# A change to a kernel

A Trainium2 kernel in raw Bass. Each change is traced through the code before it is run; then its result is given, and at the end why.

## The inputs

The reference program's inputs, by name, type and shape:

~~~text
L0_attn_x: float32 [2, 1024, 128]
L0_attn_wq: float32 [128, 128]
L0_attn_bq: float32 [128]
L0_attn_wk: float32 [128, 128]
L0_attn_bk: float32 [128]
L0_attn_wv: float32 [128, 128]
L0_attn_bv: float32 [128]
L0_attn_wo: float32 [128, 128]
L0_attn_bo: float32 [128]
L0_ffn_w1_w: float32 [512, 128]
L0_ffn_w1_s: float32 [512]
L0_ffn_w2_w: float32 [512, 128]
L0_ffn_w2_s: float32 [512]
L0_ffn_h1_w: float32 [512, 512]
L0_ffn_h1_s: float32 [512]
L0_ffn_h2_w: float32 [512, 512]
L0_ffn_h2_s: float32 [512]
L0_ffn_w3_w: float32 [128, 512]
L0_ffn_w3_s: float32 [128]
~~~

## The kernel

This version passes the check below. Parts that the changes do not touch are left out, as marked.

~~~python
from contextlib import ExitStack
import concourse.bass as bass
from concourse import mybir
ALU = mybir.AluOpType
ACT = mybir.ActivationFunctionType
AX = mybir.AxisListType
F32 = mybir.dt.float32
F32R = mybir.dt.float32r
BF16 = mybir.dt.bfloat16
P = 128
B, L, D = 2, 1024, 128
H, DH = 16, 8
HID = 512
TOK = B * L
SCALE = 1.0 / H ** 0.5
EPS = 1e-5
C = 512
NC_ = TOK // C
HG = 4
NG = H // HG
G_ALL = B * NG
QC = L // C
ARENA = 16512
U_ALL = G_ALL * QC
KT = L // P
PARTS = 3
HALVES = 2
ROWS = DH * HALVES * HALVES
TROWS = ROWS + 1
MROWS = TROWS + PARTS
GROUP = 64
PAIR = HG // 2
QT = C // P
TURNS = HG * QT
LEAD = 7
TSTEP = 5
PER = 4
STEPS = PER * KT
ITERS = U_ALL // PER
LOAD_INC = [16 * 6, 16 * 2]
STORE_INC = 16 * HALVES
MROW_INC = 32
MT = HID // P
TILES = C // P
ST_BANK = [0, 1, 7, 1]
MAX_BANK, PV_BANK, T_BANK = 2, 6, 7
JOB_BANKS = [0, 1, 6, 7]
WO_BANK, X1T_BANK, INEXACT_BANK = [2, 3, 6, 7], [5, 4, 6, 7], 4
GATE_BANK, GELU_BANK, W3_BANK = 0, 4, 0
SLICE = {"w1": 0, "w2": 1, "h1": 2, "h2": 2 + MT, "w3": 2 + 2 * MT}
SLICES = 3 + 2 * MT
WINDOWS = (2, 3, 4, 2)
FLAGGED = 8
ORDER = [("gate", 0), ("gate", 1), ("h1", 0), ("h1", 1), ("gate", 2), ("gate", 3)]
ORDER += [("h1", c) for c in (2, 3)] + [("h2", c) for c in range(NC_)]
RING = 4
MOVES = [(0, 0, 8), (1, 0, 6), (1, 6, 7), (1, 7, 8)]
MOVED = [16 * HG * ((u1 - u0 + QC - 1) // QC) for _, u0, u1 in MOVES]
PIECES = [(3, 0, 2), (3, 2, 4)]
JOBS = [("k", 0), ("k", 1), ("q", 0), ("q", 1), ("k", 2), ("k", 3), ("q", 2), ("q", 3)]
def head_of(t):
    return 2 * (t % 2) + t % TURNS // (2 * QT), t % TURNS // 2 % QT
def build(nc, xT, x, wqT, wkT, wvT, woT, bq, bk, bv, bo, w1T, w2T, h1T, h2T, w3T,
          w1s, w2s, h1s, h2s, w3s, k_dram, q_dram, den_dram, out):
    with ExitStack() as ctx:
        def sb(name, shape, dt=F32):
            return ctx.enter_context(nc.sbuf_tensor(name, shape, dt))
        def sem(name):
            return ctx.enter_context(nc.semaphore(name))
        arena = [sb(f"arena{n}", [P, PARTS * MT * TOK], BF16) for n in range(2)]
        xT_sb = sb("xT_sb", [P, TOK])
        xres = sb("xres", [P, TOK // P, D])
        wq_sb, wk_sb, wv_sb = (sb(f"w{n}_sb", [P, D]) for n in "qkv")
        wo_sb = wq_sb
# ... lines 75 to 79 left out
        bq_sb, bk_sb = sb("bq_sb", [P, 1]), sb("bk_sb", [P, 1])
        bv_bc, bo_bc, s3_bc = (sb(n, [P, D]) for n in ("bv_bc", "bo_bc", "s3_bc"))
        s_sb = {n: sb(f"{n}_sb", [P, MT]) for n in ("w1s", "w2s", "h1s", "h2s")}
        ident, ident_bf = sb("ident", [P, P]), sb("ident_bf", [P, P], BF16)
        hid = [a[:, :].rearrange("p (i m t) -> p i m t", i=PARTS, m=MT) for a in arena]
        qx = nc.alloc_sbuf_tensor_at("qx", [P, 2, QC, PAIR, C], F32R, offset=ARENA)
        kx = nc.alloc_sbuf_tensor_at("kx", [P, 2, PAIR, L], F32R, offset=ARENA + 2 * QC * PAIR * C * 4)
# ... lines 87 to 89 left out
        prt = sb("prt", [P, 2 * PARTS * TOK], BF16)
        high = prt[:, 0:4 * TOK].bitcast(F32).rearrange("p (n t) -> p n t", n=2)
        part = {n: (high[:, a], low[:, a]) for a, n in enumerate("qk")}
        den = prt[:, 0:2 * TOK].bitcast(F32)
        x1T = prt[:, 2 * TOK:5 * TOK].rearrange("p (i t) -> p i t", i=PARTS)
        gate = prt[:, 5 * TOK:6 * TOK].bitcast(F32).rearrange("p (s c) -> p s c", s=2)
        attn_c = xT_sb
# ... lines 97 to 105 left out
        hf = sb("hf", [P, RING, C])
        nonzero = hf[:, :, :].rearrange("p n c -> p (n c)").bitcast(BF16)\
# ... lines 108 to 116 left out
        ps = ctx.enter_context(nc.psum_tensor("ps", [P, 8, C], F32))
        ps_t = ps[:, T_BANK, :].bitcast(BF16)[:, 0:P]
        in_x = [sem(f"in_x{c}") for c in range(NC_)]
        in_k, in_q, in_v = sem("in_k"), sem("in_q"), sem("in_v")
        in_bk, in_bq = sem("in_bk"), sem("in_bq")
        in_mid = sem("in_mid")
        in_ffn = sem("in_ffn")
        zeros_set = sem("zeros_set")
        rows_set = sem("rows_set")
        ones_set = sem("ones_set")
        ident_ready = sem("ident_ready")
        job_done = sem("job_done")
        v_proj = sem("v_proj")
        split_high = sem("split_high")
        split_low = sem("split_low")
        v_ready = sem("v_ready")
        k_out = [sem(f"k_out{b}") for b in range(B)]
        q_out = [sem(f"q_out{c}") for c in range(NC_)]
        rows_in = [[sem(f"rows_in{s}{c}") for c in range(QC)] for s in range(2)]
# ... lines 136 to 143 left out
        scores = sem("scores")
        exp_done = sem("exp_done")
# ... lines 146 to 184 left out
        def _(sp):
            xT_c = xT.rearrange("p (c t) -> c p t", c=NC_)
            sp.dma_start(xT_sb[:, 0:C], xT_c[0]).then_inc(in_x[0], 16)
            sp.dma_start(bk_sb[:], bk).then_inc(in_bk, 16)
            sp.dma_start(xT_sb[:, C:2 * C], xT_c[1]).then_inc(in_x[1], 16)
            sp.dma_start(bq_sb[:], bq).then_inc(in_bq, 16)
            sp.dma_start(wv_sb[:], wvT).then_inc(in_v, 16)
            for c in range(2, NC_):
                sp.dma_start(xT_sb[:, c * C:(c + 1) * C], xT_c[c]).then_inc(in_x[c], 16)
            sp.dma_start(bv_bc[:], bv.partition_broadcast(P)).then_inc(in_v, 16)
            def store_k(b, j):
                sp.dma_start(k_dram[j, :, b * NG:(b + 1) * NG].rearrange("d g h t -> (g h) d t"),
                             part["k"][j][:, b * L:(b + 1) * L]).then_inc(k_out[b], 16)
            def store_q(c, i):
                b, qc = c // QC, c % QC
                sp.dma_start(q_dram[i, :, qc, b * NG:(b + 1) * NG].rearrange("d g h t -> (g h) d t"),
                             part["q"][i][:, c * C:(c + 1) * C]).then_inc(q_out[c], 16)
            def load_k(g, slot):
                for r in range(2):
                    for j in range(HALVES):
                        at = r * GROUP + j * HALVES * DH
                        src = k_dram[j, :, bass.ds(g, 1), r * PAIR:(r + 1) * PAIR].rearrange("d o h t -> o d (h t)")
                        sp.dma_start(kx[at:at + HALVES * DH, slot].bitcast(F32).rearrange("r h t -> r (h t)"),
                                     src.broadcast_to([HALVES, DH, PAIR * L])).then_inc(rows_in[slot][0], 16)
            def load_q(g, slot, qc):
                for r in range(2):
                    src = q_dram[:, :, qc, bass.ds(g, 1), r * PAIR:(r + 1) * PAIR]\
                        .rearrange("i d o h t -> o (i d) (h t)")
                    sp.dma_start(qx[r * GROUP:r * GROUP + ROWS, slot, qc].bitcast(F32).rearrange("r h t -> r (h t)"),
                                 src.broadcast_to([HALVES, HALVES * DH, PAIR * C])).then_inc(rows_in[slot][qc], 16)
            def load_rows(g, slot):
                load_k(g, slot)
                load_q(g, slot, 0)
                load_q(g, slot, 1)
            def load_max(i, w):
                slot, qc = w // QC % 2, w % QC
                sp.wait_ge(max_copied, i * PER + w + 1)
                for r in range(2):
                    sp.dma_start(qx[r * GROUP + TROWS:r * GROUP + MROWS, slot, qc].bitcast(F32)
                                 .rearrange("i h t -> i (h t)"),
                                 mT[PARTS * TURNS // 2 * r:PARTS * TURNS // 2 * (r + 1), w % 2, :])\
                      .then_inc(mrow_in[w % 2], 16)
            sp.wait_ge(split_high, 2)
            store_k(0, 0)
            sp.wait_ge(split_low, 2)
            store_k(0, 1)
            sp.wait_ge(split_high, 3)
            store_q(0, 0)
            sp.wait_ge(split_low, 3)
            store_q(0, 1)
            sp.wait_ge(k_out[0], STORE_INC)
            load_k(0, 0)
            sp.wait_ge(q_out[0], STORE_INC)
            load_q(0, 0, 0)
            sp.wait_ge(split_low, 4)
            for i in range(HALVES):
                store_q(1, i)
            sp.wait_ge(q_out[1], STORE_INC)
            load_q(0, 0, 1)
            load_rows(1, 1)
            load_max(0, 0)
            sp.wait_ge(split_low, 6)
            for j in range(HALVES):
                store_k(1, j)
            for c in range(QC):
                sp.wait_ge(split_low, 7 + c)
                for i in range(HALVES):
                    store_q(QC + c, i)
            sp.wait_ge(k_out[1], STORE_INC)
            for c in (2, 3):
                sp.wait_ge(q_out[c], STORE_INC)
            for dst, src in ((w_sb[:, SLICE["w1"], :], w1T), (w_sb[:, SLICE["w2"], :], w2T),
                             (w_sb[:, SLICE["h1"]:SLICE["h1"] + MT, :], h1T.rearrange("(k p) o -> p k o", p=P)),
                             (w_sb[:, SLICE["h2"]:SLICE["h2"] + MT, :], h2T.rearrange("(k p) o -> p k o", p=P)),
                             (w_sb[:, SLICE["w3"], :].rearrange("p (k o) -> p k o", k=MT),
                              w3T.rearrange("(k p) o -> p k o", p=P))):
                sp.dma_start(dst, src).then_inc(in_w, 16)
            with sp.Fori(0, ITERS - 1) as i:
                load_max(i, 1)
                load_max(i, 2)
                sp.wait_ge(scores, i * (STEPS * HG) + STEPS * HG // 2)
                load_rows(i * 2 + 2, 0)
                load_max(i, 3)
                load_max(i, 4)
                sp.wait_ge(scores, i * (STEPS * HG) + STEPS * HG)
                load_rows(i * 2 + 3, 1)
            sp.dma_start(xres[:], x.rearrange("(t p) d -> p t d", p=P)).then_inc(in_mid, 16)
            sp.dma_start(bo_bc[:], bo.partition_broadcast(P)).then_inc(in_mid, 16)
            sp.dma_start(wo_sb[:], woT).then_inc(in_mid, 16)
            for dst, src in ((s3_bc[:], w3s.partition_broadcast(P)),
                             (s_sb["w1s"][:], w1s), (s_sb["w2s"][:], w2s),
                             (s_sb["h1s"][:], h1s), (s_sb["h2s"][:], h2s)):
                sp.dma_start(dst, src).then_inc(in_ffn, 16)
            def gather(n):
                b, u0, u1 = MOVES[n]
                sp.wait_ge(unit_out, b * 8 + u1)
                for j in range(HG):
                    row = attn[32 * j + DH:32 * j + DH + 1, b * 8 + u0:b * 8 + u1, :]
                    sp.dma_start(den_c[n][32 * j:32 * j + 32, :],
                                 row.rearrange("o u c -> o (u c)").rearrange("o (x y) -> o x y", x=32))\
                      .then_inc(den_in[n], 16)
# ... lines 286 to 323 left out
            def store(n, c, t0, t1):
                sp.wait_ge(out_ready, n + 1)
                at = bass.ds(c * TILES + t0, t1 - t0)
                sp.dma_start(out_t[:, at, :], xres[:, at, :]).then_inc(out_in, 16)
# ... lines 328 to 333 left out
        def _(act):
            act.dma_start(wk_sb[:], wkT).then_inc(in_k, 16)
            act.dma_start(wq_sb[:], wqT).then_inc(in_q, 16)
            def warm(func):
                nc.scalar.activation(warmed[:], zeros[:, 0:1], func)
            act.wait_ge(zeros_set, 1)
            warm(ACT.Exp)
            act.wait_ge(in_bk, 16)
            for n, (name, c) in enumerate(JOBS):
                if n == 2:
                    act.wait_ge(in_bq, 16)
                act.wait_ge(job_done, n + 1)
                nc.scalar.activation(part[name][0][:, c * C:(c + 1) * C].bitcast(F32R), ps[:, JOB_BANKS[n % 4], :],
                                     ACT.Identity, bias=(bq_sb if name == "q" else bk_sb)[:, 0:1])\
                  .then_inc(split_high, 1)
            def exps(i, k, heads=range(HG)):
                for h in heads:
                    act.wait_ge(scores, i * (STEPS * HG) + k * HG + h + 1)
                    nc.scalar.activation(probs[:, k % 2, h, :], ps[:, ST_BANK[h], :], ACT.Exp,
                                         scale=SCALE).then_inc(exp_done, 1)
            attn_flat = arena[1][:, 0:2 * U_ALL * C].bitcast(F32)
            def copy_max(i, w):
                act.wait_ge(max_turned, i * PER + w + 1)
                nc.scalar.activation(mT[:, w % 2, :], ps_t, ACT.Copy).then_inc(max_copied, 1)
            def units(i, last):
                for k in range(STEPS):
                    if not (last and k == STEPS - 1):
                        exps(i, k + 1, (0, 1, 2))
                    if k % KT == KT - 1:
                        act.wait_ge(pv_done, i * STEPS + k + 1)
                        nc.scalar.activation(attn_flat[:, bass.ds(i * (PER * C) + k // KT * C, C)],
                                             ps[:, PV_BANK, :], ACT.Copy).then_inc(unit_out, 1)
                    if not (last and k == STEPS - 1):
                        exps(i, k + 1, (3,))
                    if k % KT == TSTEP and not (last and k // KT == PER - 1):
                        copy_max(i, k // KT + 1)
            copy_max(0, 0)
# ... lines 371 to 381 left out
                                         scale=s_sb["w1s"][:, m:m + 1]).then_inc(tile_act, 1)
# ... lines 383 to 393 left out
            def third(order, name, c, m):
                act.wait_ge(left1, order * MT + m + 1)
                nc.scalar.activation(hid[name == "h1"][:, 1, m, bass.ds(c * C, C)], hf[:, m % RING, :],
                                     ACT.Copy).then_inc(part2, 1)
# ... lines 398 to 427 left out
        def _(pool):
            nc.gpsimd.memset(zeros[:], 0.0).then_inc(zeros_set, 1)
            nc.gpsimd.memset(ones[:], 1.0).then_inc(ones_set, 1)
            none = zeros[:, 0:1].broadcast_to([P, C])
            nc.gpsimd.memset(ident[:], 1.0).then_inc(ident_ready, 1)
            pool.wait_ge(ident_ready, 1)
            nc.gpsimd.affine_select(out=ident[:], in_=ident[:], compare_op=ALU.is_equal, fill=0.0, base=0,
                                    pattern=[[-1, P]], channel_multiplier=1).then_inc(ident_ready, 1)
            pool.wait_ge(ident_ready, 2)
            nc.gpsimd.tensor_copy(ident_bf[:], ident[:]).then_inc(ident_ready, 1)
            pool.wait_ge(ident_ready, 3)
            for slot in range(2):
                for r in range(2):
                    at = slice(r * GROUP + ROWS, (r + 1) * GROUP)
                    nc.gpsimd.memset(kx[at, slot].bitcast(F32), 1.0).then_inc(ones_set, 1)
                    pool.wait_ge(ones_set, slot * 2 + r + 2)
            nc.gpsimd.memset(power[:], -0.5).then_inc(ones_set, 1)
            nc.gpsimd.memset(v_pad[:], 1.0).then_inc(ones_set, 1)
            nc.gpsimd.memset(mpart[:], 0.0).then_inc(ones_set, 1)
            pool.wait_ge(ones_set, 8)
            def stage_v(g, slot):
                nc.gpsimd.tensor_copy(
                    v_pad[:, slot, :, :, 0:DH],
                    v_sb[:, :, :, :].rearrange("p g k (h d) -> p (g k) h d", h=HG)[:, bass.ds(g * KT, KT), :, :]
                ).then_inc(v_staged, 1)
            def split_max(i, w):
                m, rest = (t.rearrange("p (r n) -> p r n", r=2) for t in (negmax[:, w % 2, :], mrest[:]))
                none = zeros[:, :].rearrange("p (r n) -> p r n", r=2)
                parts = mpart[:, w % 2, 0:PARTS * TURNS].rearrange("p (r i n) -> p i r n", r=2, i=PARTS)
                done = i * (3 * PER) + 3 * w
                pool.wait_ge(max_taken, i * (PER * TURNS) + w * TURNS + TURNS)
                nc.gpsimd.tensor_tensor(parts[:, 0], m, none, ALU.add).then_inc(msplit_step, 1)
                pool.wait_ge(msplit_step, done + 1)
                nc.gpsimd.tensor_tensor(rest, m, parts[:, 0], ALU.subtract).then_inc(msplit_step, 1)
                pool.wait_ge(msplit_step, done + 2)
                nc.gpsimd.tensor_tensor(parts[:, 1], rest, none, ALU.add).then_inc(msplit_step, 1)
                pool.wait_ge(msplit_step, done + 3)
                nc.gpsimd.tensor_tensor(parts[:, 2], rest, parts[:, 1], ALU.subtract).then_inc(max_split, 1)
            pool.wait_ge(v_ready, 2)
            stage_v(0, 0)
            stage_v(1, 1)
            split_max(0, 0)
            pool.wait_ge(v_ready, NC_)
            def split_w(n):
                w, first, second, third = w_sb[:, n, :], w_first[:, n, :], w_more[:, n, 0, :], w_more[:, n, 1, :]
                nc.gpsimd.tensor_tensor(first, w, none, ALU.add).then_inc(w_step, 1)
                pool.wait_ge(w_step, n * 4 + 1)
                nc.gpsimd.tensor_tensor(w_left[:], w, first, ALU.subtract).then_inc(w_step, 1)
                pool.wait_ge(w_step, n * 4 + 2)
                nc.gpsimd.tensor_tensor(second, w_left[:], none, ALU.add).then_inc(w_step, 1)
                pool.wait_ge(w_step, n * 4 + 3)
                nc.gpsimd.tensor_tensor(third, w_left[:], second, ALU.subtract).then_inc(w_step, 1)
                pool.wait_ge(w_step, n * 4 + 4)
# ... lines 481 to 496 left out
            def third_x1(c):
                pool.wait_ge(x1_split, 3 * c + 3)
                nc.gpsimd.tensor_tensor(x1T[:, 2, c * C:(c + 1) * C], xr[:, c % 2, :],
                                        x1T[:, 1, c * C:(c + 1) * C], ALU.subtract).then_inc(x1T_ready, 1)
# ... lines 501 to 541 left out
        def _(dve):
            def split(n):
                name, c = JOBS[n]
                at = slice(c * C, (c + 1) * C)
                dve.wait_ge(split_high, n + 1)
                nc.vector.scalar_tensor_tensor(
                    out=part[name][1][:, at].bitcast(F32R), in0=ps[:, JOB_BANKS[n % 4], :],
                    scalar=(bq_sb if name == "q" else bk_sb)[:, 0:1], in1=part[name][0][:, at],
                    op0=ALU.add, op1=ALU.subtract).then_inc(split_low, 1)
            for slot in range(2):
                for r in range(2):
                    at = slice(r * GROUP + ROWS, r * GROUP + TROWS)
                    nc.vector.memset(qx[at, slot].bitcast(F32), 0.0).then_inc(rows_set, 1)
            dve.wait_ge(in_bk, 16)
            dve.wait_ge(in_bq, 16)
            for n in range(4):
                split(n)
            dve.wait_ge(in_v, 32)
            for c in range(NC_):
                dve.wait_ge(v_proj, c + 1)
                b, k0 = c // (NC_ // B), (c % (NC_ // B)) * TILES
                nc.vector.tensor_tensor(
                    v_sb[:, b * NG:(b + 1) * NG, k0:k0 + TILES, :],
                    ps[:, MAX_BANK + c, :].rearrange("p (t g e) -> p g t e", t=TILES, g=NG),
                    bv_bc[:, :].rearrange("p (g e) -> p g e", g=NG).unsqueeze(2)
                    .broadcast_to([P, NG, TILES, HG * DH]),
                    ALU.add).then_inc(v_ready, 1)
            for n in range(4, len(JOBS)):
                split(n)
            def turn(i, t):
                dve.wait_ge(max_scores, i * (PER * TURNS) + t + 1)
                if t % TURNS == 0 and t >= 2 * TURNS:
                    dve.wait_ge(max_split, i * PER + t // TURNS - 1)
                bank = MAX_BANK + 2 * (t % 2)
                h, q = head_of(t)
                nc.vector.tensor_reduce(negmax[:, t // TURNS % 2, h * QT + q:h * QT + q + 1],
                                        ps[:, bank:bank + 2, :], AX.XY, ALU.max, negate=True)\
                  .then_inc(max_taken, 1)
# ... lines 580 to 585 left out
            def invert(n):
                dve.wait_ge(den_in[n], 64)
                nc.vector.reciprocal(den_c[n][:], den_c[n][:]).then_inc(den_ready, 1)
# ... lines 589 to 601 left out
            def flag(n0, n1):
                dve.wait_ge(w_step, 4 * n1)
                nc.vector.tensor_scalar(nonzero[:, 0:n1 - n0, :], w_more[:, n0:n1, 0, :], 0.0, None,
                                        ALU.not_equal).then_inc(flagged, 1)
# ... lines 606 to 635 left out
            def first_apply(c):
                if c == 0:
                    dve.wait_ge(v_staged, G_ALL)
                normalize(c, c % 2, x1[:, c * TILES:(c + 1) * TILES, :]).then_inc(x1_ready, 1)
# ... lines 640 to 715 left out
            def last_apply(n):
                c, t0, t1, bank, slot = pieces[n]
                normalize(n + NC_, slot, xres[:, c * TILES + t0:c * TILES + t1, :]).then_inc(out_ready, 1)
# ... lines 719 to 736 left out
            last_apply(4)
        @block.tensor
        def _(pe):
            for n, (name, c) in enumerate(JOBS):
                pe.wait_ge(in_x[c], 16)
                if n == 0:
                    pe.wait_ge(in_k, 16)
                if n == 2:
                    pe.wait_ge(in_q, 16)
                if n >= 4:
                    pe.wait_ge(split_low, n - 3)
                nc.tensor.matmul(ps[:, JOB_BANKS[n % 4], :], (wq_sb if name == "q" else wk_sb)[:],
                                 xT_sb[:, c * C:(c + 1) * C], start=True, stop=True).then_inc(job_done, 1)
                if n == 3:
                    pe.wait_ge(in_v, 32)
                    for c in range(NC_):
                        pe.wait_ge(in_x[c], 16)
                        for t in range(TILES):
                            ins = nc.tensor.matmul(ps[:, MAX_BANK + c, t * P:(t + 1) * P],
                                                   xT_sb[:, c * C + t * P:c * C + (t + 1) * P], wv_sb[:],
                                                   start=True, stop=True)
                        ins.then_inc(v_proj, 1)
            def turn(i, t, half):
                slot, qc, (h, q) = t // (QC * TURNS) % 2, t // TURNS % QC, head_of(t)
                at, h = slice(h // PAIR * GROUP, h // PAIR * GROUP + TROWS), h % PAIR
                if half == 0:
                    if t >= 2:
                        pe.wait_ge(max_taken, i * (PER * TURNS) + t - 1)
                    if t % TURNS == 0:
                        inc = LOAD_INC[qc]
                        pe.wait_ge(rows_in[slot][qc], i * inc + (t // (PER * TURNS) + 1) * inc)
                ins = nc.tensor.matmul(ps[:, MAX_BANK + 2 * (t % 2) + half, :],
                                       qx[at, slot, qc, h, q * P:(q + 1) * P],
                                       kx[at, slot, h, half * C:(half + 1) * C], start=True, stop=True)
                if half == 1:
                    ins.then_inc(max_scores, 1)
            def turn_max(i, w):
                pe.wait_ge(max_split, i * PER + w + 1)
                if w > 0:
                    pe.wait_ge(exp_done, i * (STEPS * HG) + ((w - 1) * KT + TSTEP + 1) * HG + 3)
                nc.tensor.transpose(ps_t, mpart[:, w % 2, :], ident_bf[:])\
                  .then_inc(max_turned, 1)
            def score(i, k, h, last=False):
                w, kt = k // KT, k % KT
                slot, qc = w // QC % 2, w % QC
                if k > 0 or h == 3:
                    pe.wait_ge(exp_done, i * (STEPS * HG) + k * HG + (1 - HG, 0, 3 - HG, 2)[h])
                if h == 2 and kt == TSTEP + 2 and not (last and w == PER - 1):
                    pe.wait_ge(max_copied, i * PER + w + 2)
                if kt == 0 and h == 0:
                    pe.wait_ge(mrow_in[w % 2], i * (PER // 2 * MROW_INC) + (w // 2 + 1) * MROW_INC)
                at = slice(h // PAIR * GROUP, h // PAIR * GROUP + MROWS)
                nc.tensor.matmul(ps[:, ST_BANK[h], :], kx[at, slot, h % PAIR, kt * P:(kt + 1) * P],
                                 qx[at, slot, qc, h % PAIR, :], start=True, stop=True)\
                  .then_inc(scores, 1)
            def product(i, k):
                w, kt = k // KT, k % KT
                if kt == 0 and w % QC == 0:
                    pe.wait_ge(v_staged, i * (PER // QC) + w // QC + 1)
                pe.wait_ge(exp_done, i * (STEPS * HG) + k * HG + HG)
                for h in range(HG):
                    ins = nc.tensor.matmul(ps[32 * h:32 * h + 32, PV_BANK, :], v_pad[:, w // QC, kt, h, :],
                                           probs[:, k % 2, h, :], start=(kt == 0), stop=(kt == KT - 1),
                                           tile_position=(0, 32 * h))
                ins.then_inc(pv_done, 1)
            def busy(n):
                for _ in range(n):
                    nc.tensor.matmul(ps[:, PV_BANK, :], part["k"][0][:, 0:P // 2].bitcast(BF16),
                                     part["k"][0][:, 0:C // 2].bitcast(BF16), start=True, stop=True)
            pe.wait_ge(v_ready, NC_)
            pe.wait_ge(split_low, len(JOBS))
            pe.wait_ge(rows_set, 4)
            pe.wait_ge(ones_set, 5)
            for t in range(TURNS + LEAD):
                turn(0, t, 0)
                turn(0, t, 1)
                busy(2)
                if t == TURNS + 2:
                    pe.wait_ge(ident_ready, 3)
                    turn_max(0, 0)
            busy(2)
            for h in range(HG):
                if h == 2:
                    pe.wait_ge(max_copied, 1)
                if h == 3:
                    busy(4)
                score(0, 0, h)
            busy(3)
            def out_proj(c):
                pe.wait_ge(chunk_normed, c + 1)
                if c == 0:
                    pe.wait_ge(in_mid, 48)
                    pe.wait_ge(max_taken, U_ALL * TURNS)
                if c == 2:
                    pe.wait_ge(unit_out, U_ALL)
                for t in range(TILES):
                    at = slice(c * C + t * P, c * C + (t + 1) * P)
                    ins = nc.tensor.matmul(ps[:, WO_BANK[c], t * P:(t + 1) * P], attn_c[:, at], wo_sb[:],
                                           start=True, stop=True)
                ins.then_inc(wo_done, 1)
# ... lines 837 to 850 left out
            BEHIND = {STEPS - 9: (out_proj, 0), STEPS - 8: (out_proj, 1),
                      STEPS - 7: (count, 0, FLAGGED), STEPS - 5: (count, FLAGGED, SLICES),
                      STEPS - 4: (turn_x1, 0), STEPS - 2: (turn_x1, 1)}
            def units(i, last):
                for k in range(STEPS):
                    more = not (last and k == STEPS - 1)
                    t = TURNS + LEAD + 2 * k
                    end = PER * TURNS if last else 2 * PER * TURNS
                    for h in (0, 1, 2):
                        if more:
                            score(i, k + 1, h, last)
                    product(i, k)
                    if t < end:
                        turn(i, t, 0)
                    if more:
                        score(i, k + 1, 3)
                    if t < end:
                        turn(i, t, 1)
                    if t + 1 < end:
                        turn(i, t + 1, 0)
                        turn(i, t + 1, 1)
                    if k % KT == TSTEP and not (last and k // KT == PER - 1):
                        turn_max(i, k // KT + 1)
                    if last and k in BEHIND:
                        stage, *of = BEHIND[k]
                        stage(*of)
# ... lines 877 to 882 left out
                def product(n, a, j, k, start, stop):
                    stationary, moving = operands(n, a, j, k)
                    return nc.tensor.matmul(dsts[n], stationary, moving, start=start, stop=stop)
# ... lines 886 to 899 left out
            def weight(a, n, cols):
                return w_first[:, n, cols] if a == 0 else w_more[:, n, a - 1, cols]
# ... lines 902 to 935 left out
            def h2_chunk(c):
                pe.wait_ge(hid_ready, c * MT + 5 * MT)
                for m in range(MT):
                    gelu_tile(c + 8, "h2", c, m)
# ... lines 940 to 956 left out
def kernel(L0_attn_x, L0_attn_wq, L0_attn_bq, L0_attn_wk, L0_attn_bk, L0_attn_wv, L0_attn_bv,
# ... lines 958 to 962 left out
    def columns(v, n):
        return np.ascontiguousarray(np.asarray(v).reshape(n, -1).T)
    def turned(w):
        return np.ascontiguousarray(np.asarray(w).T)
# ... lines 967 to 978 left out
    }
    nc = bacc.Bacc("TRN2", target_bir_lowering=False, num_devices=1)
    args = {n: nc.dram_tensor(f"in_{n}", a.shape, F32, kind="ExternalInput").ap() for n, a in arrays.items()}
    k_dram = nc.dram_tensor("parts_k", (HALVES, DH, G_ALL, HG, L), F32, kind="Internal").ap()
    q_dram = nc.dram_tensor("parts_q", (HALVES, DH, QC, G_ALL, HG, C), F32, kind="Internal").ap()
    den_dram = nc.dram_tensor("den", (B, HG, NG, L), F32, kind="Internal").ap()
    out = nc.dram_tensor("out", (TOK, D), F32, kind="ExternalOutput").ap()
    build(nc, k_dram=k_dram, q_dram=q_dram, den_dram=den_dram, out=out, **args)
# ... lines 987 to 989 left out
~~~

## The check

Each version is built for the chip and then run in the instruction-level simulator with its race detector on. The run must end, and the outputs must be finite and agree with the reference within bounds. A version can fail by a data race, a semaphore race, a deadlock, NaN or inf, wrong values, a read of memory that it has not written, or a refusal by the build. The simulator fills memory that was never written with NaN and refuses most reads of bytes that still belong to an earlier tile.

## Change 1, to the kernel above

~~~diff
--- before.py
+++ after.py
@@ -37,7 +37,7 @@
 PER = 4
 STEPS = PER * KT
 ITERS = U_ALL // PER
-LOAD_INC = [16 * 6, 16 * 2]
+LOAD_INC = [16 * 8, 16 * 4]
 STORE_INC = 16 * HALVES
 MROW_INC = 32
 MT = HID // P
@@ -45,6 +45,7 @@
 ST_BANK = [0, 1, 7, 1]
 MAX_BANK, PV_BANK, T_BANK = 2, 6, 7
 JOB_BANKS = [0, 1, 6, 7]
+HEADS = [1, 0, 2, 3]
 WO_BANK, X1T_BANK, INEXACT_BANK = [2, 3, 6, 7], [5, 4, 6, 7], 4
 GATE_BANK, GELU_BANK, W3_BANK = 0, 4, 0
 SLICE = {"w1": 0, "w2": 1, "h1": 2, "h2": 2 + MT, "w3": 2 + 2 * MT}
@@ -58,6 +59,8 @@
 MOVED = [16 * HG * ((u1 - u0 + QC - 1) // QC) for _, u0, u1 in MOVES]
 PIECES = [(3, 0, 2), (3, 2, 4)]
 JOBS = [("k", 0), ("k", 1), ("q", 0), ("q", 1), ("k", 2), ("k", 3), ("q", 2), ("q", 3)]
+EARLY = 4
+WARM, FILL = 9, 26
 def head_of(t):
     return 2 * (t % 2) + t % TURNS // (2 * QT), t % TURNS // 2 % QT
 def build(nc, xT, x, wqT, wkT, wvT, woT, bq, bk, bv, bo, w1T, w2T, h1T, h2T, w3T,
@@ -90,6 +93,7 @@
         prt = sb("prt", [P, 2 * PARTS * TOK], BF16)
         high = prt[:, 0:4 * TOK].bitcast(F32).rearrange("p (n t) -> p n t", n=2)
         part = {n: (high[:, a], low[:, a]) for a, n in enumerate("qk")}
+        proj = prt[:, 4 * TOK:6 * TOK].bitcast(F32).rearrange("p (n c) -> p n c", c=C)
         den = prt[:, 0:2 * TOK].bitcast(F32)
         x1T = prt[:, 2 * TOK:5 * TOK].rearrange("p (i t) -> p i t", i=PARTS)
         gate = prt[:, 5 * TOK:6 * TOK].bitcast(F32).rearrange("p (s c) -> p s c", s=2)
@@ -129,6 +133,10 @@
         v_proj = sem("v_proj")
         split_high = sem("split_high")
         split_low = sem("split_low")
+        proj_ready = sem("proj_ready")
+        split_late = sem("split_late")
+        warm_set = sem("warm_set")
+        k_first, q_first = sem("k_first"), sem("q_first")
         v_ready = sem("v_ready")
         k_out = [sem(f"k_out{b}") for b in range(B)]
         q_out = [sem(f"q_out{c}") for c in range(NC_)]
@@ -192,26 +200,30 @@
             for c in range(2, NC_):
                 sp.dma_start(xT_sb[:, c * C:(c + 1) * C], xT_c[c]).then_inc(in_x[c], 16)
             sp.dma_start(bv_bc[:], bv.partition_broadcast(P)).then_inc(in_v, 16)
-            def store_k(b, j):
-                sp.dma_start(k_dram[j, :, b * NG:(b + 1) * NG].rearrange("d g h t -> (g h) d t"),
-                             part["k"][j][:, b * L:(b + 1) * L]).then_inc(k_out[b], 16)
-            def store_q(c, i):
+            def store_k(b, j, g0, g1, done):
+                rows = slice(g0 * HG * DH, g1 * HG * DH)
+                sp.dma_start(k_dram[b * NG + g0:b * NG + g1, :, :, j].rearrange("g h d t -> (g h d) t"),
+                             part["k"][j][rows, b * L:(b + 1) * L]).then_inc(done, 16)
+            def store_q(c, i, g0, g1, done):
                 b, qc = c // QC, c % QC
-                sp.dma_start(q_dram[i, :, qc, b * NG:(b + 1) * NG].rearrange("d g h t -> (g h) d t"),
-                             part["q"][i][:, c * C:(c + 1) * C]).then_inc(q_out[c], 16)
+                rows = slice(g0 * HG * DH, g1 * HG * DH)
+                sp.dma_start(q_dram[i, qc, b * NG + g0:b * NG + g1].rearrange("g h d j t -> (g h d) j t"),
+                             part["q"][i][rows, c * C:(c + 1) * C].unsqueeze(1)
+                             .broadcast_to([(g1 - g0) * HG * DH, HALVES, C])).then_inc(done, 16)
             def load_k(g, slot):
                 for r in range(2):
-                    for j in range(HALVES):
-                        at = r * GROUP + j * HALVES * DH
-                        src = k_dram[j, :, bass.ds(g, 1), r * PAIR:(r + 1) * PAIR].rearrange("d o h t -> o d (h t)")
-                        sp.dma_start(kx[at:at + HALVES * DH, slot].bitcast(F32).rearrange("r h t -> r (h t)"),
-                                     src.broadcast_to([HALVES, DH, PAIR * L])).then_inc(rows_in[slot][0], 16)
+                    for i in range(HALVES):
+                        at = r * GROUP + i * HALVES * DH
+                        src = k_dram[bass.ds(g, 1), r * PAIR:(r + 1) * PAIR].rearrange("o h d j t -> (o d j) h t")
+                        sp.dma_start(kx[at:at + HALVES * DH, slot].bitcast(F32), src).then_inc(rows_in[slot][0], 16)
             def load_q(g, slot, qc):
                 for r in range(2):
-                    src = q_dram[:, :, qc, bass.ds(g, 1), r * PAIR:(r + 1) * PAIR]\
-                        .rearrange("i d o h t -> o (i d) (h t)")
-                    sp.dma_start(qx[r * GROUP:r * GROUP + ROWS, slot, qc].bitcast(F32).rearrange("r h t -> r (h t)"),
-                                 src.broadcast_to([HALVES, HALVES * DH, PAIR * C])).then_inc(rows_in[slot][qc], 16)
+                    for i in range(HALVES):
+                        at = r * GROUP + i * HALVES * DH
+                        src = q_dram[i, qc, bass.ds(g, 1), r * PAIR:(r + 1) * PAIR]\
+                            .rearrange("o h d j t -> (o d j) h t")
+                        sp.dma_start(qx[at:at + HALVES * DH, slot, qc].bitcast(F32), src)\
+                          .then_inc(rows_in[slot][qc], 16)
             def load_rows(g, slot):
                 load_k(g, slot)
                 load_q(g, slot, 0)
@@ -225,40 +237,48 @@
                                  mT[PARTS * TURNS // 2 * r:PARTS * TURNS // 2 * (r + 1), w % 2, :])\
                       .then_inc(mrow_in[w % 2], 16)
             sp.wait_ge(split_high, 2)
-            store_k(0, 0)
+            store_k(0, 0, 0, 1, k_first)
             sp.wait_ge(split_low, 2)
-            store_k(0, 1)
-            sp.wait_ge(split_high, 3)
-            store_q(0, 0)
-            sp.wait_ge(split_low, 3)
-            store_q(0, 1)
-            sp.wait_ge(k_out[0], STORE_INC)
+            store_k(0, 1, 0, 1, k_first)
+            sp.wait_ge(k_first, STORE_INC)
             load_k(0, 0)
-            sp.wait_ge(q_out[0], STORE_INC)
-            load_q(0, 0, 0)
             sp.wait_ge(split_low, 4)
             for i in range(HALVES):
-                store_q(1, i)
+                store_q(1, i, 0, NG, q_out[1])
+            for j in range(HALVES):
+                store_k(0, j, 1, NG, k_out[0])
+            for i in range(HALVES):
+                store_q(0, i, 1, NG, q_out[0])
             sp.wait_ge(q_out[1], STORE_INC)
             load_q(0, 0, 1)
+            sp.wait_ge(k_out[0], STORE_INC)
+            sp.wait_ge(q_out[0], STORE_INC)
             load_rows(1, 1)
-            load_max(0, 0)
-            sp.wait_ge(split_low, 6)
-            for j in range(HALVES):
-                store_k(1, j)
-            for c in range(QC):
-                sp.wait_ge(split_low, 7 + c)
-                for i in range(HALVES):
-                    store_q(QC + c, i)
-            sp.wait_ge(k_out[1], STORE_INC)
-            for c in (2, 3):
-                sp.wait_ge(q_out[c], STORE_INC)
             for dst, src in ((w_sb[:, SLICE["w1"], :], w1T), (w_sb[:, SLICE["w2"], :], w2T),
                              (w_sb[:, SLICE["h1"]:SLICE["h1"] + MT, :], h1T.rearrange("(k p) o -> p k o", p=P)),
                              (w_sb[:, SLICE["h2"]:SLICE["h2"] + MT, :], h2T.rearrange("(k p) o -> p k o", p=P)),
                              (w_sb[:, SLICE["w3"], :].rearrange("p (k o) -> p k o", k=MT),
                               w3T.rearrange("(k p) o -> p k o", p=P))):
                 sp.dma_start(dst, src).then_inc(in_w, 16)
+            load_max(0, 0)
+            sp.wait_ge(split_late, 2)
+            for j in range(HALVES):
+                store_k(1, j, 0, NG, k_out[1])
+            for c in range(QC):
+                sp.wait_ge(split_late, 3 + c)
+                for i in range(HALVES):
+                    store_q(QC + c, i, 0, NG, q_out[QC + c])
+            sp.wait_ge(job_done, len(JOBS))
+            sp.dma_start(xres[:], x.rearrange("(t p) d -> p t d", p=P)).then_inc(in_mid, 16)
+            sp.dma_start(bo_bc[:], bo.partition_broadcast(P)).then_inc(in_mid, 16)
+            sp.dma_start(wo_sb[:], woT).then_inc(in_mid, 16)
+            for dst, src in ((s3_bc[:], w3s.partition_broadcast(P)),
+                             (s_sb["w1s"][:], w1s), (s_sb["w2s"][:], w2s),
+                             (s_sb["h1s"][:], h1s), (s_sb["h2s"][:], h2s)):
+                sp.dma_start(dst, src).then_inc(in_ffn, 16)
+            sp.wait_ge(k_out[1], STORE_INC)
+            for c in (2, 3):
+                sp.wait_ge(q_out[c], STORE_INC)
             with sp.Fori(0, ITERS - 1) as i:
                 load_max(i, 1)
                 load_max(i, 2)
@@ -268,13 +288,6 @@
                 load_max(i, 4)
                 sp.wait_ge(scores, i * (STEPS * HG) + STEPS * HG)
                 load_rows(i * 2 + 3, 1)
-            sp.dma_start(xres[:], x.rearrange("(t p) d -> p t d", p=P)).then_inc(in_mid, 16)
-            sp.dma_start(bo_bc[:], bo.partition_broadcast(P)).then_inc(in_mid, 16)
-            sp.dma_start(wo_sb[:], woT).then_inc(in_mid, 16)
-            for dst, src in ((s3_bc[:], w3s.partition_broadcast(P)),
-                             (s_sb["w1s"][:], w1s), (s_sb["w2s"][:], w2s),
-                             (s_sb["h1s"][:], h1s), (s_sb["h2s"][:], h2s)):
-                sp.dma_start(dst, src).then_inc(in_ffn, 16)
             def gather(n):
                 b, u0, u1 = MOVES[n]
                 sp.wait_ge(unit_out, b * 8 + u1)
@@ -338,17 +351,41 @@
                 nc.scalar.activation(warmed[:], zeros[:, 0:1], func)
             act.wait_ge(zeros_set, 1)
             warm(ACT.Exp)
+            def bias(name):
+                return (bq_sb if name == "q" else bk_sb)[:, 0:1]
+            def store_q_first(i):
+                act.dma_start(q_dram[i, 0, 0:1].rearrange("g h d j t -> (g h d) j t"),
+                              part["q"][i][0:HG * DH, 0:C].unsqueeze(1).broadcast_to([HG * DH, HALVES, C]))\
+                   .then_inc(q_first, 16)
             act.wait_ge(in_bk, 16)
-            for n, (name, c) in enumerate(JOBS):
+            for n, (name, c) in enumerate(JOBS[:EARLY]):
                 if n == 2:
                     act.wait_ge(in_bq, 16)
                 act.wait_ge(job_done, n + 1)
-                nc.scalar.activation(part[name][0][:, c * C:(c + 1) * C].bitcast(F32R), ps[:, JOB_BANKS[n % 4], :],
-                                     ACT.Identity, bias=(bq_sb if name == "q" else bk_sb)[:, 0:1])\
-                  .then_inc(split_high, 1)
-            def exps(i, k, heads=range(HG)):
-                for h in heads:
-                    act.wait_ge(scores, i * (STEPS * HG) + k * HG + h + 1)
+                nc.scalar.activation(part[name][0][:, c * C:(c + 1) * C].bitcast(F32R), ps[:, JOB_BANKS[n], :],
+                                     ACT.Identity, bias=bias(name)).then_inc(split_high, 1)
+                if (name, c) == ("q", 0):
+                    act.wait_ge(split_high, n + 1)
+                    store_q_first(0)
+            act.wait_ge(split_low, 3)
+            store_q_first(1)
+            act.wait_ge(q_first, STORE_INC)
+            for r in range(2):
+                for i in range(HALVES):
+                    at = r * GROUP + i * HALVES * DH
+                    act.dma_start(qx[at:at + HALVES * DH, 0, 0].bitcast(F32),
+                                  q_dram[i, 0, 0, r * PAIR:(r + 1) * PAIR].rearrange("h d j t -> (d j) h t"))\
+                       .then_inc(rows_in[0][0], 16)
+            for n, (name, c) in enumerate(JOBS[EARLY:]):
+                act.wait_ge(job_done, EARLY + n + 1)
+                nc.scalar.activation(proj[:, n, :], ps[:, JOB_BANKS[n], :], ACT.Identity, bias=bias(name))\
+                  .then_inc(proj_ready, 1)
+                act.wait_ge(proj_ready, n + 1)
+                nc.scalar.activation(part[name][0][:, c * C:(c + 1) * C].bitcast(F32R), proj[:, n, :],
+                                     ACT.Copy).then_inc(split_high, 1)
+            def exps(i, k):
+                for n, h in enumerate(HEADS):
+                    act.wait_ge(scores, i * (STEPS * HG) + k * HG + n + 1)
                     nc.scalar.activation(probs[:, k % 2, h, :], ps[:, ST_BANK[h], :], ACT.Exp,
                                          scale=SCALE).then_inc(exp_done, 1)
             attn_flat = arena[1][:, 0:2 * U_ALL * C].bitcast(F32)
@@ -358,13 +395,11 @@
             def units(i, last):
                 for k in range(STEPS):
                     if not (last and k == STEPS - 1):
-                        exps(i, k + 1, (0, 1, 2))
+                        exps(i, k + 1)
                     if k % KT == KT - 1:
                         act.wait_ge(pv_done, i * STEPS + k + 1)
                         nc.scalar.activation(attn_flat[:, bass.ds(i * (PER * C) + k // KT * C, C)],
                                              ps[:, PV_BANK, :], ACT.Copy).then_inc(unit_out, 1)
-                    if not (last and k == STEPS - 1):
-                        exps(i, k + 1, (3,))
                     if k % KT == TSTEP and not (last and k // KT == PER - 1):
                         copy_max(i, k // KT + 1)
             copy_max(0, 0)
@@ -429,13 +464,7 @@
             nc.gpsimd.memset(zeros[:], 0.0).then_inc(zeros_set, 1)
             nc.gpsimd.memset(ones[:], 1.0).then_inc(ones_set, 1)
             none = zeros[:, 0:1].broadcast_to([P, C])
-            nc.gpsimd.memset(ident[:], 1.0).then_inc(ident_ready, 1)
-            pool.wait_ge(ident_ready, 1)
-            nc.gpsimd.affine_select(out=ident[:], in_=ident[:], compare_op=ALU.is_equal, fill=0.0, base=0,
-                                    pattern=[[-1, P]], channel_multiplier=1).then_inc(ident_ready, 1)
-            pool.wait_ge(ident_ready, 2)
-            nc.gpsimd.tensor_copy(ident_bf[:], ident[:]).then_inc(ident_ready, 1)
-            pool.wait_ge(ident_ready, 3)
+            pool.wait_ge(ones_set, 1)
             for slot in range(2):
                 for r in range(2):
                     at = slice(r * GROUP + ROWS, (r + 1) * GROUP)
@@ -445,6 +474,13 @@
             nc.gpsimd.memset(v_pad[:], 1.0).then_inc(ones_set, 1)
             nc.gpsimd.memset(mpart[:], 0.0).then_inc(ones_set, 1)
             pool.wait_ge(ones_set, 8)
+            nc.gpsimd.memset(ident[:], 1.0).then_inc(ident_ready, 1)
+            pool.wait_ge(ident_ready, 1)
+            nc.gpsimd.affine_select(out=ident[:], in_=ident[:], compare_op=ALU.is_equal, fill=0.0, base=0,
+                                    pattern=[[-1, P]], channel_multiplier=1).then_inc(ident_ready, 1)
+            pool.wait_ge(ident_ready, 2)
+            nc.gpsimd.tensor_copy(ident_bf[:], ident[:]).then_inc(ident_ready, 1)
+            pool.wait_ge(ident_ready, 3)
             def stage_v(g, slot):
                 nc.gpsimd.tensor_copy(
                     v_pad[:, slot, :, :, 0:DH],
@@ -466,6 +502,11 @@
             pool.wait_ge(v_ready, 2)
             stage_v(0, 0)
             stage_v(1, 1)
+            for n, (name, c) in enumerate(JOBS[EARLY:]):
+                at = slice(c * C, (c + 1) * C)
+                pool.wait_ge(split_high, EARLY + n + 1)
+                nc.gpsimd.tensor_tensor(part[name][1][:, at], proj[:, n, :], part[name][0][:, at],
+                                        ALU.subtract).then_inc(split_late, 1)
             split_max(0, 0)
             pool.wait_ge(v_ready, NC_)
             def split_w(n):
@@ -548,13 +589,15 @@
                     out=part[name][1][:, at].bitcast(F32R), in0=ps[:, JOB_BANKS[n % 4], :],
                     scalar=(bq_sb if name == "q" else bk_sb)[:, 0:1], in1=part[name][0][:, at],
                     op0=ALU.add, op1=ALU.subtract).then_inc(split_low, 1)
-            for slot in range(2):
+            def no_rows(slot):
                 for r in range(2):
                     at = slice(r * GROUP + ROWS, r * GROUP + TROWS)
                     nc.vector.memset(qx[at, slot].bitcast(F32), 0.0).then_inc(rows_set, 1)
+            nc.vector.memset(hf[:, 0, 0:C // 2], 0.0).then_inc(warm_set, 1)
+            no_rows(0)
             dve.wait_ge(in_bk, 16)
             dve.wait_ge(in_bq, 16)
-            for n in range(4):
+            for n in range(EARLY):
                 split(n)
             dve.wait_ge(in_v, 32)
             for c in range(NC_):
@@ -566,8 +609,7 @@
                     bv_bc[:, :].rearrange("p (g e) -> p g e", g=NG).unsqueeze(2)
                     .broadcast_to([P, NG, TILES, HG * DH]),
                     ALU.add).then_inc(v_ready, 1)
-            for n in range(4, len(JOBS)):
-                split(n)
+            no_rows(1)
             def turn(i, t):
                 dve.wait_ge(max_scores, i * (PER * TURNS) + t + 1)
                 if t % TURNS == 0 and t >= 2 * TURNS:
@@ -737,25 +779,34 @@
             last_apply(4)
         @block.tensor
         def _(pe):
-            for n, (name, c) in enumerate(JOBS):
+            def busy(n):
+                for _ in range(n):
+                    nc.tensor.matmul(ps[:, PV_BANK, :], nonzero[:, 0, 0:P], nonzero[:, 0, :], start=True, stop=True)
+            def job(n):
+                name, c = JOBS[n]
                 pe.wait_ge(in_x[c], 16)
-                if n == 0:
-                    pe.wait_ge(in_k, 16)
-                if n == 2:
-                    pe.wait_ge(in_q, 16)
-                if n >= 4:
-                    pe.wait_ge(split_low, n - 3)
+                if n >= EARLY:
+                    pe.wait_ge(split_low, n - EARLY + 1)
                 nc.tensor.matmul(ps[:, JOB_BANKS[n % 4], :], (wq_sb if name == "q" else wk_sb)[:],
                                  xT_sb[:, c * C:(c + 1) * C], start=True, stop=True).then_inc(job_done, 1)
-                if n == 3:
-                    pe.wait_ge(in_v, 32)
-                    for c in range(NC_):
-                        pe.wait_ge(in_x[c], 16)
-                        for t in range(TILES):
-                            ins = nc.tensor.matmul(ps[:, MAX_BANK + c, t * P:(t + 1) * P],
-                                                   xT_sb[:, c * C + t * P:c * C + (t + 1) * P], wv_sb[:],
-                                                   start=True, stop=True)
-                        ins.then_inc(v_proj, 1)
+            pe.wait_ge(warm_set, 1)
+            busy(WARM)
+            pe.wait_ge(in_k, 16)
+            job(0)
+            job(1)
+            pe.wait_ge(in_q, 16)
+            job(2)
+            job(3)
+            pe.wait_ge(in_v, 32)
+            for c in range(NC_):
+                pe.wait_ge(in_x[c], 16)
+                for t in range(TILES):
+                    ins = nc.tensor.matmul(ps[:, MAX_BANK + c, t * P:(t + 1) * P],
+                                           xT_sb[:, c * C + t * P:c * C + (t + 1) * P], wv_sb[:],
+                                           start=True, stop=True)
+                ins.then_inc(v_proj, 1)
+            pe.wait_ge(split_low, 3)
+            busy(FILL)
             def turn(i, t, half):
                 slot, qc, (h, q) = t // (QC * TURNS) % 2, t // TURNS % QC, head_of(t)
                 at, h = slice(h // PAIR * GROUP, h // PAIR * GROUP + TROWS), h % PAIR
@@ -780,10 +831,10 @@
                 w, kt = k // KT, k % KT
                 slot, qc = w // QC % 2, w % QC
                 if k > 0 or h == 3:
-                    pe.wait_ge(exp_done, i * (STEPS * HG) + k * HG + (1 - HG, 0, 3 - HG, 2)[h])
+                    pe.wait_ge(exp_done, i * (STEPS * HG) + k * HG + (2 - HG, 0, 3 - HG, 1)[h])
                 if h == 2 and kt == TSTEP + 2 and not (last and w == PER - 1):
                     pe.wait_ge(max_copied, i * PER + w + 2)
-                if kt == 0 and h == 0:
+                if kt == 0 and h == HEADS[0]:
                     pe.wait_ge(mrow_in[w % 2], i * (PER // 2 * MROW_INC) + (w // 2 + 1) * MROW_INC)
                 at = slice(h // PAIR * GROUP, h // PAIR * GROUP + MROWS)
                 nc.tensor.matmul(ps[:, ST_BANK[h], :], kx[at, slot, h % PAIR, kt * P:(kt + 1) * P],
@@ -793,35 +844,35 @@
                 w, kt = k // KT, k % KT
                 if kt == 0 and w % QC == 0:
                     pe.wait_ge(v_staged, i * (PER // QC) + w // QC + 1)
-                pe.wait_ge(exp_done, i * (STEPS * HG) + k * HG + HG)
+                pe.wait_ge(exp_done, i * (STEPS * HG) + k * HG + HG + (1 if kt == 0 else 0))
                 for h in range(HG):
                     ins = nc.tensor.matmul(ps[32 * h:32 * h + 32, PV_BANK, :], v_pad[:, w // QC, kt, h, :],
                                            probs[:, k % 2, h, :], start=(kt == 0), stop=(kt == KT - 1),
                                            tile_position=(0, 32 * h))
                 ins.then_inc(pv_done, 1)
-            def busy(n):
-                for _ in range(n):
-                    nc.tensor.matmul(ps[:, PV_BANK, :], part["k"][0][:, 0:P // 2].bitcast(BF16),
-                                     part["k"][0][:, 0:C // 2].bitcast(BF16), start=True, stop=True)
             pe.wait_ge(v_ready, NC_)
-            pe.wait_ge(split_low, len(JOBS))
-            pe.wait_ge(rows_set, 4)
-            pe.wait_ge(ones_set, 5)
+            pe.wait_ge(rows_set, 2)
+            pe.wait_ge(ones_set, 3)
             for t in range(TURNS + LEAD):
                 turn(0, t, 0)
                 turn(0, t, 1)
-                busy(2)
+                if t < 2 * EARLY:
+                    if t % 2 == 1:
+                        job(EARLY + t // 2)
+                else:
+                    if t == 2 * EARLY:
+                        pe.wait_ge(proj_ready, EARLY)
+                    busy(1)
                 if t == TURNS + 2:
                     pe.wait_ge(ident_ready, 3)
                     turn_max(0, 0)
-            busy(2)
-            for h in range(HG):
+            busy(4)
+            pe.wait_ge(rows_set, 4)
+            pe.wait_ge(ones_set, 5)
+            for h in HEADS:
                 if h == 2:
                     pe.wait_ge(max_copied, 1)
-                if h == 3:
-                    busy(4)
                 score(0, 0, h)
-            busy(3)
             def out_proj(c):
                 pe.wait_ge(chunk_normed, c + 1)
                 if c == 0:
@@ -856,19 +907,12 @@
                     more = not (last and k == STEPS - 1)
                     t = TURNS + LEAD + 2 * k
                     end = PER * TURNS if last else 2 * PER * TURNS
-                    for h in (0, 1, 2):
+                    for n, h in enumerate(HEADS):
+                        if t + n // 2 < end:
+                            turn(i, t + n // 2, n % 2)
                         if more:
                             score(i, k + 1, h, last)
                     product(i, k)
-                    if t < end:
-                        turn(i, t, 0)
-                    if more:
-                        score(i, k + 1, 3)
-                    if t < end:
-                        turn(i, t, 1)
-                    if t + 1 < end:
-                        turn(i, t + 1, 0)
-                        turn(i, t + 1, 1)
                     if k % KT == TSTEP and not (last and k // KT == PER - 1):
                         turn_max(i, k // KT + 1)
                     if last and k in BEHIND:
@@ -979,8 +1023,8 @@
     }
     nc = bacc.Bacc("TRN2", target_bir_lowering=False, num_devices=1)
     args = {n: nc.dram_tensor(f"in_{n}", a.shape, F32, kind="ExternalInput").ap() for n, a in arrays.items()}
-    k_dram = nc.dram_tensor("parts_k", (HALVES, DH, G_ALL, HG, L), F32, kind="Internal").ap()
-    q_dram = nc.dram_tensor("parts_q", (HALVES, DH, QC, G_ALL, HG, C), F32, kind="Internal").ap()
+    k_dram = nc.dram_tensor("parts_k", (G_ALL, HG, DH, HALVES, L), F32, kind="Internal").ap()
+    q_dram = nc.dram_tensor("parts_q", (HALVES, QC, G_ALL, HG, DH, HALVES, C), F32, kind="Internal").ap()
     den_dram = nc.dram_tensor("den", (B, HG, NG, L), F32, kind="Internal").ap()
     out = nc.dram_tensor("out", (TOK, D), F32, kind="ExternalOutput").ap()
     build(nc, k_dram=k_dram, q_dram=q_dram, den_dram=den_dram, out=out, **args)
~~~

### Trace

1. The hunks, in order.
   - Constants: `LOAD_INC` becomes [128, 64]; `HEADS`, `EARLY` and `WARM, FILL` are new.
   - `proj` is a new view of `prt`, columns 4·TOK to 6·TOK. Five new semaphores are added.
   - SP: stores and loads of `k_dram`/`q_dram` take a new layout and group ranges. The weight, `xres`, `bo_bc`, `wo_sb` and scale loads move earlier.
   - ACT: early and late jobs are split, the first q store and load are issued here, and `exps` runs in `HEADS` order.
   - Pool: `ident` moves later, and the low halves of the late jobs are computed here.
   - DVE: `hf` is memset, `no_rows(1)` moves later, and only four splits remain.
   - PE: `busy` reads `nonzero`, jobs 4..7 go inside the first turns, and turns and scores are interleaved. DRAM shapes change.

2. Do the new DRAM layout and row order still multiply matching halves? The store writes `k_dram[..., j]` as `(g h d) t` from partitions g·32+h·8+d, with nested strides, so those dims merge. `load_k` fills rows i·16+(d j) with k half j at d, for both i. `load_q` fills row i·16+(d j) from `q_dram[i, ..., d, j, t]`, where j is a broadcast copy of half i. Row (i,d,j) therefore gives q_i[d]·k_j[d], all four products once, over 32 = ROWS rows. The old code gave the same sum in another row order. Shapes match: [16, 2, 1024] for kx and [16, 2, 512] for qx. In `"(o d j) h t"`, o has size 1; whether the builder merges it is not printed, and the values need no stride from it.

3. Semaphore totals. `load_k` issues 4 DMAs and `load_q` 4, so qc 0 receives 8·16 = 128 and qc 1 receives 64, which equals `LOAD_INC`. For slot 0 qc 0 the first time, SP gives 64 and ACT gives 64 on `rows_in[0][0]`. The only first wait is for the full 128, so no subset can meet it; the next load of that slot follows `scores` ≥ 64. `k_first`, `q_first`, `k_out` and `q_out` each take two stores, 32 = STORE_INC.

4. Are DRAM reads ordered after the writes? `load_k(0, 0)` follows `k_first` = 32, which covers group 0. ACT's q load follows `q_first` = 32. `load_q(0, 0, 1)` follows `q_out[1]`, and `load_rows(1, 1)` follows `k_out[0]` and `q_out[0]`, covering groups 1..3. Batch 1 is waited on through `k_out[1]`, `q_out[2]` and `q_out[3]` before the Fori. The full counts are used, which the Trainium skill's DMA page says is the only value meaning that all data landed.

5. Is `busy` reading written memory? `flag` pairs `nonzero[:, 0:n1-n0, :]` with 512-wide `w_more` slices, so `nonzero[:, 0, :]` is 512 bf16, or 256 fp32 of `hf[:, 0]`. `nc.vector.memset(hf[:, 0, 0:C // 2], 0.0)` writes precisely those, and `pe.wait_ge(warm_set, 1)` precedes the read. The calls of `flag` are in lines left out; a DVE turn from t = 23 on follows every `busy` on PE.

6. Bank 6 is both `busy`'s target and job 2's bank. Nine warm matmuls precede job 2 on PE. `busy(FILL)` follows `pe.wait_ge(split_low, 3)`, by which time ACT and DVE have read job 2. Late jobs: t = 1, 3, 5, 7 issue jobs 4..7 into banks 0, 1, 6, 7 with waits `split_low` ≥ 1, 2, 3, 4. ACT reads them with `JOB_BANKS[n]`, n = 0..3, the same banks. The next `busy(1)` is at t = 8 behind `proj_ready` ≥ 4, so bank 6 has been read; `turn_max` at t = 18 finds bank 7 free for the same reason. Turns use banks 2..5, released by `v_ready` ≥ NC_.

7. Could the front deadlock? The first turn needs 128 on `rows_in[0][0]`: SP needs `split_low` 2 and ACT needs `split_low` 3, and DVE makes those from jobs 0..2 alone. ACT then reaches `job_done` 5, which PE gives at t = 1. Turns wait on DVE, whose remaining work is `split(3)`, the v adds and `no_rows(1)`. Pool's late splits need `split_high` 5..8, behind `v_ready` 2, then `split_max(0, 0)` needs `max_taken` 16. No edge returns to ACT's `copy_max(0, 0)`, which comes after the late jobs. SP's `load_max(0, 0)` blocks late stores only until that copy.

8. Late split values: ACT writes `proj` = psum + bias, waits `proj_ready`, and writes the rounded high. Pool waits `split_high` EARLY+n+1 and subtracts in SBUF, so PSUM is not touched by GpSimd. The low is no longer written as F32R. It is the exact remainder. `proj` is 4·512 fp32 = 8192 B, as is its slice of `prt`; it overlaps x1T and gate, written later. DVE's writes there come after `max_split`, which Pool gives after these reads.

9. Scores by hand. The order 1, 0, 2, 3 uses banks 1, 0, 7, 1. At step k: h=1 waits 4k, so last step's head 3 (position 3) is out of bank 1. h=0 waits 4k−2, position 1 of the last step. h=2 waits 4k−1, position 2. h=3 waits 4k+1, this step's head 1. Every number is the last exp of that bank. ACT's `scores` waits use n+1, matching the issue order. `turn_max` waits (k+1)·4+3, which still counts head 2 as third, so bank 7 is free. The `mrow_in` wait sits on `HEADS[0]`, the first issued.

10. PV bank at unit borders: at ACT k = 7, `exps(i, 8)` runs, then the copy, then `exps(i, 9)`. Does product(8) wait long enough? It waits 8·4+4+1 = 37, the first exp of step 9, issued behind the copy in ACT's strict FIFO. Its score was issued earlier in the same PE trip, so the wait can be met. At k = 0 it wants 5, with step 1's scores issued; at last, k = 24 wants 101, and step 25 exists.

11. Interleaved turns: trip k gives t with halves 0, 1, then t+1 with halves 0, 1, starting at 23. Turn 32 falls at k = 4 and turn 64 at k = 20, where `load_rows` into slot 0 needed only `scores` ≥ 64, reached by k = 14. At k = 31, t reaches 86. `turn_max` for window w has turns through 16w+18 behind it. Slot 1's constants are waited on by `rows_set` 4 and `ones_set` 5 before any turn t ≥ 32. For slot 0, `ones_set` 3 is the ones memset and both kx memsets.

12. Moved loads: `wo_sb` is `wq_sb`, and `sp.wait_ge(job_done, len(JOBS))` closes the overwrite. `xres`, `bo_bc`, `s3_bc` and `s_sb` are their own tensors in the printed lines. `w_sb` is declared in lines left out, so its placement cannot be confirmed.

13. Weighing: the riskiest new access is the late jobs sharing bank 6 with `busy`, closed by `pe.wait_ge(proj_ready, EARLY)`. The doubts left are the unseen placement of `w_sb` and the size-1 merge. No printed line gives a fault, so the forecast is a pass.

Verdict before the run: it passes the check (chance of passing: 84 in 100).

### Result

The version passed the check.

## Why change 1 passed

A near version failed with a data race:

~~~text
RaceCondition: Serialization hazard (Pool instruction with Q7 core 2 writing SBUF partitions 32-47 then Pool instruction with Q7 core 0 writing SBUF partitions 32-47): the earlier instruction is Pool instruction #6 and engine Pool is only synchronized with Pool instructions through #4 when the current instruction issues; two Q7 cores both reading, or both writing, the same 16 SBUF partitions at the same time can corrupt data and hang the Pool engine (seen on trn2 hardware). Make the Pool engine wait for the earlier instruction's completion before it issues the current one.
Earlier instruction:
[cut]
~~~

From that version to this one:

~~~diff
--- before.py
+++ after.py
@@ -465,4 +465,5 @@
             nc.gpsimd.memset(ones[:], 1.0).then_inc(ones_set, 1)
             none = zeros[:, 0:1].broadcast_to([P, C])
+            pool.wait_ge(ones_set, 1)
             for slot in range(2):
                 for r in range(2):
~~~

The easiest place to break was Pool's opening. The old kernel ran the `ident` block between `nc.gpsimd.memset(ones[:], 1.0)` and the first `kx` memset. Its `pool.wait_ge(ident_ready, 1)` and later waits held Pool until the full-width memsets were finished. The change moves that block below `pool.wait_ge(ones_set, 8)`, so those waits go with it.

ROWS is 32, so the first `kx` memset starts at partition 32 and covers 32 to 63. Counted from that start, core 0 writes 32 to 47. In the `ones` memset, which starts at 0, core 2 writes 32 to 47. That is the pair of cores in the message. The likely pair is the `ones` memset as #6 and the first `kx` memset; the message names only #6 and the cores.

The added `pool.wait_ge(ones_set, 1)` closes it, and is the only difference between the versions. The message gives the rule: Pool must wait for completion before a different core writes the same 16 partitions. The Trainium skill's GPSIMD page adds that consecutive Pool instructions are no barrier between cores. Since each core runs in order, completion of `ones` also covers `zeros`. The three later `kx` memsets are held by `pool.wait_ge(ones_set, slot * 2 + r + 2)`, that is 2, 3 and 4; the last value, 5, holds the `power` memset.

The trace in hindsight. No step met the place that decides, though: step 1 only notes "`ident` moves later", and no step lists the waits that moved with it or counts cores for memsets starting at partitions 0 and 32. Step 11 reads `ones_set` 3 for PE's sake alone. The pass was thus forecast without closing this risk.

The step named riskiest, 6, holds: `proj_ready` ≥ 4 comes before the next `busy(1)`. Step 8 speaks only of DVE's writes: the printed writer of `x1T[:, 2]`, the part of `x1T` under `proj`, is Pool's `third_x1`, which follows the late splits behind Pool's own waits on `msplit_step` in `split_max(0, 0)`. Step 8 rested on left-out lines for who writes `gate`, and step 5 for the calls of `flag`; step 12 left the placement of `w_sb` open. The passing run settles these doubts, and the merge of the size-1 dim, for the simulator only; the chip was not run.

To carry over. When a block with waits moves away from between two Pool instructions, count the Q7 cores from each operand's start partition, and check that a completion wait still separates instructions that give the same 16 partitions to different cores.
